# A change to a kernel

A Trainium2 kernel in raw Bass. Each change is traced through the code before it is run; then its result is given, and at the end why.

## The inputs

The reference program's inputs, by name, type and shape:

~~~text
x: float32 [1, 128, 256]
ctx_1024: float32 [1, 12544, 256]
mask_BxS2_ff1: float32 [1, 12544]
mask_BxSxS2_bk0: bool [1, 128, 12544]
L0_xattn_gamma_x: float32 [256]
L0_xattn_beta_x: float32 [256]
L0_xattn_gamma_l: float32 [256]
L0_xattn_beta_l: float32 [256]
L0_xattn_Wq: float32 [256, 512]
L0_xattn_Wkv: float32 [256, 1024]
L0_xattn_Wo: float32 [512, 256]
L0_attn_W_in: float32 [1024, 256]
L0_attn_conv_w: float32 [512, 1, 4]
L0_attn_conv_b: float32 [512]
L0_attn_A_log: float32 [512, 16]
L0_attn_D: float32 [512]
L0_attn_W_out: float32 [256, 512]
L0_ffn_shared_w1: float32 [256, 1024]
L0_ffn_shared_b1: float32 [1024]
L0_ffn_shared_w2: float32 [1024, 256]
L0_ffn_shared_b2: float32 [256]
L0_ffn_router_w: float32 [256, 8]
L0_ffn_router_b: float32 [8]
L0_ffn_exp_w1: float32 [8, 256, 1024]
L0_ffn_exp_b1: float32 [8, 1024]
L0_ffn_exp_w2: float32 [8, 1024, 256]
L0_ffn_exp_b2: float32 [8, 256]
L1_xattn_wq: float32 [256, 256]
L1_xattn_bq: float32 [256]
L1_xattn_wk: float32 [256, 256]
L1_xattn_bk: float32 [256]
L1_xattn_wv: float32 [256, 256]
L1_xattn_bv: float32 [256]
L1_attn_time_mix_k: float32 [1, 1, 256]
L1_attn_time_mix_v: float32 [1, 1, 256]
L1_attn_time_mix_r: float32 [1, 1, 256]
L1_attn_time_mix_g: float32 [1, 1, 256]
L1_attn_time_decay: float32 [16]
L1_attn_time_faaaa: float32 [16]
L1_attn_W_r: float32 [256, 256]
L1_attn_W_k: float32 [256, 256]
L1_attn_W_v: float32 [256, 256]
L1_attn_W_g: float32 [256, 256]
L1_attn_W_o: float32 [256, 256]
L1_attn_ln_w: float32 [256]
L1_attn_ln_b: float32 [256]
L1_ffn_W1: float32 [8, 256, 1024]
L1_ffn_b1: float32 [8, 1024]
L1_ffn_W2: float32 [8, 1024, 256]
L1_ffn_b2: float32 [8, 256]
L1_ffn_Wr: float32 [256, 8]
L1_ffn_br: float32 [8]
L2_xattn_ln_g: float32 [256]
L2_xattn_ln_b: float32 [256]
L2_xattn_w_in: float32 [1024, 256]
L2_xattn_wp_w1: float32 [128, 256]
L2_xattn_wp_b1: float32 [128]
L2_xattn_wp_ln_g: float32 [128]
L2_xattn_wp_ln_b: float32 [128]
L2_xattn_wp_w2: float32 [3, 128]
L2_xattn_wp_b2: float32 [3]
L2_xattn_w_out: float32 [256, 1024]
L2_xattn_b_out: float32 [256]
L2_attn_W_in: float32 [256, 1024]
L2_attn_W_conv: float32 [512, 1, 4]
L2_attn_b_conv: float32 [512]
L2_attn_W_xproj: float32 [512, 48]
L2_attn_W_dt: float32 [16, 512]
L2_attn_b_dt: float32 [512]
L2_attn_A_log: float32 [512, 16]
L2_attn_D: float32 [512]
L2_attn_W_out: float32 [512, 256]
L2_ffn_w1: float32 [256, 128]
L2_ffn_b1: float32 [128]
L2_ffn_w2: float32 [128, 8]
L2_ffn_b2: float32 [8]
L2_ffn_expert_W: float32 [8, 256, 256]
L2_ffn_expert_b: float32 [8, 256]
L3_attn_Wq: float32 [256, 256]
L3_attn_bq: float32 [256]
L3_attn_Wk: float32 [256, 256]
L3_attn_bk: float32 [256]
L3_attn_Wv: float32 [256, 256]
L3_attn_bv: float32 [256]
L3_ffn_W1: float32 [8, 256, 1024]
L3_ffn_b1: float32 [8, 1024]
L3_ffn_W2: float32 [8, 1024, 256]
L3_ffn_b2: float32 [8, 256]
~~~

## The kernel

This version passes the check below. Parts that the changes do not touch are left out, as marked.

~~~python
from contextlib import ExitStack
import numpy as np
import concourse.bass as bass
from concourse import mybir
P = 128
DIM = 256
DC = DIM // P
BANK = 512
EPS = 1e-5
ALU = mybir.AluOpType
ACT = mybir.ActivationFunctionType
AX = mybir.AxisListType
# ... lines 13 to 16 left out
TILES = 7
# ... lines 18 to 29 left out
class Stage:
# ... lines 31 to 36 left out
    def sb(self, name, shape, dt=F32):
        return self.memory.enter_context(self.nc.sbuf_tensor(f"{self.name}_{name}", shape, dt))
    def psum(self, name, banks=1):
        shape = [P, BANK] if banks == 1 else [P, banks, BANK]
        return self.memory.enter_context(self.nc.psum_tensor(f"{self.name}_{name}", shape, F32))
    def sem(self, name):
        if name not in self.sems:
            self.sems[name] = self.memory.enter_context(self.nc.semaphore(f"{self.name}_{name}"))
        return self.sems[name]
# ... lines 46 to 59 left out
    S.unstarted = []
def after(eng, sem, n):
    eng.wait_ge(sem, n + 1)
class Link:
    def __init__(self, eng, sem):
        self.eng, self.sem, self.n = eng, sem, 0
# ... lines 66 to 71 left out
        self.sem, self.total = sem, 0
# ... lines 73 to 75 left out
def run_ahead(eng, steps, first, both, second, started=False):
# ... lines 77 to 83 left out
def norm_vector(dve, link, S, tag, x, xn, w, rows=P):
# ... lines 85 to 92 left out
def norm_scalar(act, S, tag, w, rows=P):
    act.wait_ge(S.sem(tag + "_var"), 1)
    act.activation(w[:rows, 9:10], w[:rows, 8:9], ACT.Sqrt).then_inc(S.sem(tag + "_std"), 1)
def turn_tensor(pe, S, tag, xn, ps, ident, ready=None):
    pe.wait_ge(S.sem(ready or tag + "_xn"), 1)
    for c in range(DC):
        last = pe.transpose(ps[:, c * P:(c + 1) * P], xn[:, c * P:(c + 1) * P], ident[:, :])
# ... lines 100 to 124 left out
    act.activation(probs, probs, ACT.Exp, accum_out=w[:, 1:2]).then_inc(S.sem(tag + "_exp"), 1)
class ExpertWeights:
    def __init__(self, nc, name, pairs, depth=4, small=()):
        self.S, self.pairs, self.depth = Stage(nc, name + "w"), pairs, depth
        self.small, self.loads = {}, Loads(self.S.sem("small"))
        for key, shape, parts in small:
# ... lines 131 to 134 left out
        S, k = self.S, e % self.depth
# ... lines 136 to 143 left out
        for buffer, parts in self.small.values():
# ... lines 145 to 158 left out
        S, k, last = self.S, e % self.depth, None
# ... lines 160 to 168 left out
        S, last = self.S, None
# ... lines 170 to 175 left out
    def output(self, pe, e, hT, out, whole=True):
        S, k, last = self.S, e % self.depth, None
# ... lines 178 to 181 left out
        for f in range(8):
            last = pe.matmul(out, hT[:, f, :], self.w2[k][:, f, :], start=(whole and f == 0), stop=(whole and f == 7),
                             skip_group_check=not whole)
# ... lines 185 to 187 left out
        self.S = Stage(nc, name)
# ... lines 189 to 191 left out
        for buffer, pieces in self.buffers:
# ... lines 193 to 200 left out
def l3_attn(nc, A, R):
    H, HD = 16, 16
    R.experts = ExpertWeights(nc, "l3f", [(A["L3_ffn_W1"][e], A["L3_ffn_W2"][e]) for e in range(8)], small=[
        ("b1r", [64, P], [(slice(0, 64), A["L3_ffn_b1"].rearrange("e (f p) -> (e f) p", p=P))]),
        ("b2", [8, DIM], [(slice(0, 8), A["L3_ffn_b2"])])])
    with Stage(nc, "l3a") as S:
        w, bias = R.ahead.tensors()
# ... lines 208 to 210 left out
        pt, pqk, pv = S.psum("pt"), S.psum("pqk"), S.psum("pv")
# ... lines 212 to 229 left out
                dve.tensor_tensor(e[:, :], s[:, :], top[:, :], ALU.subtract).then_inc(S.sem("shifted"), 1)
# ... lines 231 to 241 left out
                act.wait_ge(S.sem("shifted"), 1)
# ... lines 243 to 263 left out
        steps = S.sb("steps", [P, 2, LIM])
# ... lines 265 to 269 left out
        pt, pm = S.psum("pt"), S.psum("pm")
        ph = [S.psum(f"ph{b}", 2) for b in range(2)]
        py = [S.psum(f"py{b}") for b in range(2)]
# ... lines 273 to 342 left out
class KeyStats:
# ... lines 344 to 347 left out
    def __init__(self, nc, S, A, R, mem, rows):
        def sb(name, shape, dt=F32):
            return mem.enter_context(nc.sbuf_tensor(f"{S.name}_stats_{name}", shape, dt))
        self.total, self.minus = [sb(n, [P, R.keys // P]) for n in ("total", "minus")]
        self.junk = [sb(f"junk{t}", [P, DIM]) for t in range(self.BY_SCALAR)]
        self.S, self.R, self.M = S, R, R.keys // CHUNK
# ... lines 354 to 361 left out
        self.bank = mem.enter_context(nc.psum_tensor(f"{S.name}_stats_bank", [P, BANK], F32))
    def sem(self, n):
        return self.S.sem("stats_" + n)
# ... lines 365 to 379 left out
    def squares_about_mean(self, act, m):
# ... lines 381 to 392 left out
        for t in range(self.BY_SCALAR):
            last = act.activation(self.junk[t][:, :], self.raw[b][:, t, :], ACT.Square,
                                  bias=self.minus[:, first + t:first + t + 1],
# ... lines 396 to 398 left out
        at = self.pieces[k]
        last = at.stop // TILES
# ... lines 401 to 414 left out
        at = self.pieces[k]
# ... lines 416 to 418 left out
        at = self.pieces[k]
# ... lines 420 to 422 left out
        at = self.pieces[k]
# ... lines 424 to 431 left out
        at = self.pieces[k]
# ... lines 433 to 437 left out
        self.S = S
# ... lines 439 to 443 left out
        self.rs = [S.sb(f"max_rs{b}", [P, MAX_CHUNK]) for b in range(2)]
        self.cs = [S.sb(f"max_cs{b}", [P, 2, MAX_CHUNK]) for b in range(2)]
    def sem(self, n):
        return self.S.counted("max_" + n)
# ... lines 448 to 456 left out
def rotated_keys(nc, S, A, R, qb, w_k, bias_k, other, top, chunks, seed, loads):
    nc = S.nc
    steps = R.keys // MAX_CHUNK // 2
    raw, rs, cs = loads.raw, loads.rs, loads.cs
# ... lines 461 to 463 left out
    HEADS = 4
    with ExitStack() as mem:
        def sb(name, shape, dt=F32):
            return mem.enter_context(nc.sbuf_tensor(f"{S.name}_max_{name}", shape, dt))
        def ps(name, banks=1):
            shape = [P, BANK] if banks == 1 else [P, banks, BANK]
            return mem.enter_context(nc.psum_tensor(f"{S.name}_max_{name}", shape, F32))
# ... lines 471 to 479 left out
        psc = ps("ps", HEADS)
        sem = lambda n: S.counted("max_" + n)
        number = lambda b, i: 2 * i + b
        with nc.Block() as block:
# ... lines 484 to 587 left out
            def _(act):
                def other_keys(b, i, c):
# ... lines 590 to 592 left out
                    act.activation(k1[b][:, c, :], p1[:, 0:MAX_CHUNK], ACT.Identity,
                                   bias=bias1[:, c:c + 1]).then_inc(sem("k1_read"), 1)
# ... lines 595 to 623 left out
            def _(pe):
                def project(out, w, b, cols, x):
# ... lines 626 to 629 left out
                def block_of_keys(b, i, p):
# ... lines 631 to 636 left out
                    project(pa[p], w_k, b, slice(p * P, (p + 1) * P), xin).then_inc(sem("a_proj"), 1)
                def other_keys(b, i, c):
# ... lines 639 to 641 left out
                    project(p1, w1, b, slice(c * P, (c + 1) * P), raw).then_inc(sem("k1_proj"), 1)
                def scores(b, i, p):
                    after(pe, sem(f"kb{b}"), 2 * i + p + 1)
                    after(pe, sem(f"copied{1 - p}"), 2 * number(b, i) + 2 * p)
                    for ab in range(2):
                        for hh in range(HEADS):
                            rows = slice(32 * hh, 32 * hh + 32)
                            last = pe.matmul(psc[:, hh, 0:MAX_CHUNK], qb[rows, 2 * ab + p, :], kb[b][rows, 2 * ab + p, :],
                                             start=(ab == 0), stop=(ab == 1))
                    last.then_inc(sem(f"scored{b}"), 1)
# ... lines 652 to 668 left out
            def _(pool):
# ... lines 670 to 675 left out
                def combine(b, i, p):
# ... lines 677 to 682 left out
                    pool.tensor_tensor(kf[b][:, p, :], terms[p][:, 0, :], terms[p][:, 1, :], ALU.subtract).then_inc(
                        sem(f"differences{p}"), 1)
                    pool.tensor_tensor(kf[b][:, 2 + p, :], terms[p][:, 2, :], terms[p][:, 3, :], ALU.add).then_inc(
                        sem(f"sums{p}"), 1)
# ... lines 687 to 701 left out
        g, ab, to = head_rows(n)
# ... lines 703 to 705 left out
        g, ab, to = head_rows(n)
# ... lines 707 to 714 left out
        self.S, self.rows, self.qT, self.copies = S, rows, qT, copies
# ... lines 716 to 740 left out
class KeyChunks:
    def __init__(self, nc, S, A, R, mem, heads, kc, kt_src, v_src, project, masks):
        def sb(name, shape, dt=F32):
            return mem.enter_context(nc.sbuf_tensor(f"{S.name}_att_{name}", shape, dt))
        self.S, self.masks, self.wide = S, masks, heads == 8
# ... lines 746 to 751 left out
        self.kt = [sb(f"kt{b}", [P, kc, CHUNK]) if self.wide else sb(f"kt{b}", [STACK + 3, 16, CHUNK], BF16)
                   for b in range(2)]
        self.kt_count = 16 * 4 if self.wide else 16 * len(PARTS_OF_K)
        self.vin = [sb(f"vin{b}", [P, DC, CHUNK] if project else [P, TILES, DIM]) for b in range(2)]
        if masks == "query_key":
            self.mq = [sb(f"mq{b}", [P, CHUNK], U8) for b in range(2)]
            self.mask_src = A["mask_qk"].rearrange("q (n k) -> n q k", k=CHUNK)
    def load(self, sp, b, i):
        sem = lambda n: self.S.counted("att_" + n)
        n = i * 2 + b
        if self.wide:
            heads_apart(sp, self.kt[b], self.kt_src[bass.ds(n, 1)].squeeze(0), sem(f"kt{b}"))
        else:
            parts_to_rows(sp, self.kt[b], self.kt_src[bass.ds(n, 1)].squeeze(0), PARTS_OF_K, sem(f"kt{b}"))
        sp.dma_start(self.vin[b][:, :, :], self.v_src[bass.ds(n, 1)].squeeze(0)).then_inc(sem(f"vin{b}"), 16)
        if self.masks == "query_key":
            sp.dma_start(self.mq[b][:, :], self.mask_src[bass.ds(n, 1)].squeeze(0)).then_inc(sem(f"mq{b}"), 16)
def attend(nc, S, R, heads, per_chunk, q, chunks, w_v, bias_v, top, masks, O, sums, last_tile=None, side=None):
    nc = S.nc
    wide = heads == 8
    vd = DIM // heads * (2 if wide else 1)
    steps = R.keys // CHUNK // 2
    octets = heads // 8
    mem = ExitStack()
    project = w_v is not None
    kt, vin, kt_count = chunks.kt, chunks.vin, chunks.kt_count
    with mem:
# ... lines 779 to 788 stand in the diff
            rs = sb("rs", [P, 2 * TILES])
        if masks == "query_key":
            mq = chunks.mq
# ... lines 792 to 798 stand in the diff
        pv = [mem.enter_context(nc.psum_tensor(f"{S.name}_att_pv{b}", [P, BANK], F32)) for b in range(2)]
        sem = lambda n: S.counted("att_" + n)
# ... lines 801 to 806 stand in the diff
        def tile_counts(i, t):
            return t % 2, i * vuses + t // 2
        def weighed(i, t, o):
            if wide or o:
                return sem(f"weighed{t % 2}"), i * vuses + t // 2
            return sem("weighed_first"), i * per_body + t
        def weighed_before(i, t, o):
            if wide or o == 0:
                return weighed(i, t, o)
            return sem(f"weighed{(t + 1) % 2}"), i * vuses + (t + 1) // 2
        with nc.Block() as block:
            @block.sync
            def _(sp):
                if not wide:
                    for b in range(2):
                        sp.dma_start(kt[b][STACK:STACK + 3, :, :], R.ones_row.unsqueeze(0).broadcast_to(
# ... lines 823 to 825 left out
                side.load(sp, 0)
                with sp.Fori(0, steps - 1) as i:
                    for b in range(2):
                        side.load(sp, 2 * i + b + 1)
                        done, n = weighed(i, TILES * (b + 1) - 1, octets - 1)
                        after(sp, done, n + 1)
                        if not project:
                            after(sp, sem(f"v_copied{b}"), i + 1)
                        if masks == "query_key":
                            after(sp, sem(f"mb{b}"), i + 1)
                        chunks.load(sp, b, i + 1)
                        side.spill(sp, i, b)
                for b in range(2):
                    if b == 0:
                        side.load(sp, 2 * (steps - 1) + b + 1)
                    side.spill(sp, steps - 1, b)
                side.finish(sp, steps)
            @block.vector
            def _(dve):
                if wide:
                    dve.tensor_copy(top_wide[:, :, :], top[:, :].unsqueeze(2).broadcast_to([P, heads, P])).then_inc(
                        S.sem("top_wide"), 1)
                dve.memset(zl[:, :], 0.0)
                if wide:
                    dve.memset(sums[:, :, :], 0.0)
                else:
                    for b in range(2):
                        dve.memset(v[b][:, :, vd:vd + 1], 1.0)
                dve.memset(zr[:, :], 0.0).then_inc(S.sem("constants"), 1)
                dve.wait_ge(S.sem("constants"), 1)
                if wide:
                    dve.wait_ge(S.sem("tops_made"), 1)
                    dve.tensor_copy(tops[:, :, :], psc[1][:, :, :].rearrange("p a (b q) -> p (a b) q", q=P)).then_inc(
                        S.sem("tops"), 1)
                    dve.wait_ge(S.sem("tops"), 1)
                else:
# ... lines 862 to 956 stand in the diff
                    shift.tensor(pe)
                if not wide:
                    pe.wait_ge(S.sem("ones_rows"), 32)
                def clear():
                    pe.wait_ge(S.sem("constants"), 1)
                    pe.matmul(O[:, :], zl[:, :], zr[:, :], start=True, stop=True)
                def values(i, t):
                    b, s = t // TILES, t % TILES
                    vb, j = tile_counts(i, t)
                    after(pe, sem(f"vin{b}"), (i + 1) * 16)
                    after(pe, sem(f"v{vb}"), j)
                    for d in range(DC):
                        last = pe.matmul(pv[vb][:, 0:heads * vd], vin[b][:, d, s * P:(s + 1) * P], w_v[:, d, :],
                                         start=(d == 0), stop=(d == DC - 1))
                    last.then_inc(sem(f"v_proj{vb}"), 1)
                def scores(i, t, o, keys=None):
                    b, s = t // TILES, t % TILES
                    u, j = octet_counts(i, t, o)
                    if o == 0 and s == 0 and keys is None:
                        after(pe, sem(f"kt{b}"), (i + 1) * kt_count)
                        if masks == "query_key":
                            after(pe, sem(f"mb{b}"), i + 1)
                    after(pe, sem(f"shifted{u}" if wide else f"probs{u}"), j)
                    if wide:
                        for c in range(4):
                            for g in range(2):
                                rows = slice(64 * g, 64 * g + 64)
                                lhs = kt[b][rows, c, s * P:(s + 1) * P] if keys is None else keys[rows, c, :]
                                last = pe.matmul(psc[u][:, g, c * P:(c + 1) * P], lhs, q[rows, c, :], start=(c == 0),
                                                 stop=(c == 3), skip_group_check=True)
                    for half in range(0 if wide else 2):
                        h0 = 8 * o + 4 * half
                        for k in range(4):
                            h = h0 + k
                            out = psc[u][:, half, k * P:(k + 1) * P]
                            if not wide:
                                last = pe.matmul(out, kt[b][:, h, s * P:(s + 1) * P], q.rows[:, h, :], start=(k == 0),
                                                 stop=(masks != "query_key" and k == 3), skip_group_check=True)
                        if masks == "query_key":
                            last = pe.matmul(psc[u][:, half, :].rearrange("p (k q) -> p k q", k=4),
                                             mb[b][:, s * P:(s + 1) * P],
                                             R.neg_big[:, :].unsqueeze(1).broadcast_to([P, 4, P]),
                                             start=False, stop=True, skip_group_check=True)
                    last.then_inc(sem(f"scores{u}"), 1)
                def weigh(i, t, o, vals=None):
                    u, j = octet_counts(i, t, o)
                    vb, jv = tile_counts(i, t)
# ... lines 1004 to 1010 stand in the diff
                            out = O[64 * (h % 2):64 * (h % 2) + vd, (h // 2) * P:(h // 2 + 1) * P]
                            lhs = vv[:, h, :]
# ... lines 1013 to 1019 stand in the diff
                    pe.wait_ge(S.sem("top_wide"), 1)
                    for h in range(heads):
                        last = pe.matmul(psc[1][:, h % 2, (h // 2) * P:(h // 2 + 1) * P], top_wide[:, h, :],
                                         R.ident[:, :], start=True, stop=True)
                    last.then_inc(S.sem("tops_made"), 1)
                else:
# ... lines 1026 to 1061 stand in the diff
LATE_STEPS, EARLY_STEPS = (0, 0, 2, 2, 3, 3), (5, 5, 7, 7, 9, 9, 10, 10, 12, 12)
GAP_STEP, TOP_PAIR, SPLIT_STEP, FACTOR_PAIR = 4, 6, 7, 9
class SplitKeys:
    def __init__(self, nc, S, A, R, mem, src=None, halves=False, spare=None):
        def sb(name, shape, dt=F32):
            return mem.enter_context(nc.sbuf_tensor(f"{S.name}_side_{name}", shape, dt))
        self.S, self.per_chunk = S, 2 if halves else 1
        if spare is None:
            self.xin, self.rest = sb("xin", [P, DC, CHUNK]), sb("rest", [P, DC, CHUNK])
            self.kp = [sb(f"kp{b}", [P, 3, DC, CHUNK], BF16) for b in range(self.per_chunk)]
        else:
            self.xin, self.rest, part = spare.room_for_splitting()
            self.kp = [part]
        self.kf = self.xin
        self.src = (A["ctxT"].rearrange("(c p) k -> c p k", p=P) if src is None else src).rearrange(
            "c p (n k) -> n p c k", k=CHUNK)
        self.dst = R.KS.rearrange("c p (n k) -> n p c k", k=CHUNK)
    def sem(self, n):
        return self.S.counted("side_" + n)
    def load(self, sp, m):
        after(sp, self.sem("rest"), self.per_chunk * m)
        sp.sem_inc(self.S.sem("side_begun"), 1)
        sp.dma_start(self.xin[:, :, :], self.src[bass.ds(m, 1)].squeeze(0)).then_inc(self.sem("xin"), 16)
    def spill(self, sp, i, b):
# ... lines 1086 to 1088 left out
        sp.dma_start(self.dst[bass.ds(m, 1)].squeeze(0), self.parts(b).rearrange(
# ... lines 1090 to 1092 left out
    def high(self, act, i, b, c):
        m = 2 * i + b
        if c == 0:
            if len(self.kp) == 2:
                after(act, self.sem(f"spilled{b}"), i * 16)
            else:
                after(act, self.sem(f"spilled{1 - b}"), (i + b) * 16)
            after(act, self.sem("xin"), (m + 1) * 16)
        act.activation(self.parts(b)[:, 0, c, :], self.kf[:, c, :], ACT.Copy).then_inc(self.sem("high"), 1)
# ... lines 1102 to 1104 left out
    def middle_half(self, act, i, b, c):
        after(act, self.sem("rest"), 2 * (2 * i + b) + c + 1)
        act.activation(self.parts(b)[:, 1, c, :], self.rest[:, c, :], ACT.Copy).then_inc(self.sem("middle"), 1)
    def rest_half(self, dve, i, b, c):
        m = 2 * i + b
        after(dve, self.sem("high"), 2 * m + c + 1)
        after(dve, self.sem("low"), 2 * m)
        dve.tensor_tensor(self.rest[:, c, :], self.kf[:, c, :], self.parts(b)[:, 0, c, :], ALU.subtract).then_inc(
            self.sem("rest"), 1)
    def low_half(self, dve, i, b, c):
        after(dve, self.sem("middle"), 2 * (2 * i + b) + c + 1)
        parts = self.parts(b)
        dve.tensor_tensor(parts[:, 2, c, :], self.rest[:, c, :], parts[:, 1, c, :], ALU.subtract).then_inc(
            self.sem("low"), 1)
    def subtract(self, pool, i, b):
        m = 2 * i + b
        parts = self.parts(b)
        after(pool, self.sem("high"), (m + 1) * DC)
        after(pool, self.sem("low"), m)
        pool.tensor_tensor(self.rest[:, :, :], self.kf[:, :, :], parts[:, 0], ALU.subtract).then_inc(
            self.sem("rest"), 1)
        after(pool, self.sem("middle"), m + 1)
        pool.tensor_tensor(parts[:, 2], self.rest[:, :, :], parts[:, 1], ALU.subtract).then_inc(
            self.sem("low"), 1)
# ... lines 1129 to 1136 left out
        self.high = sb("first_high", [P, DC, CHUNK], BF16)
        self.vin, self.mrow = sb("first_vin", [P, DC * CHUNK]), sb("first_mrow", [P, CHUNK])
# ... lines 1139 to 1143 left out
class Heads16:
    def __init__(self, nc, S, A, R, masks):
        self.nc, self.S, self.A, self.R, self.keyed = nc, S, A, R, masks == "key"
        first = R.first
        self.high, self.kt = [first.high], [first.kt]
# ... lines 1149 to 1159 left out
    def allocate(self, mem, q_rows, proj):
        nc, S = self.nc, self.S
        def sb(name, shape, dt=F32):
            return mem.enter_context(nc.sbuf_tensor(f"{S.name}_{name}", shape, dt))
# ... lines 1164 to 1173 left out
        self.ring = [mem.enter_context(nc.psum_tensor(f"{S.name}_ring{u}", [P, BANK], F32)) for u in range(3)]
        self.pm = [mem.enter_context(nc.psum_tensor(f"{S.name}_pm{u}", [P, 2, BANK], F32)) for u in range(2)]
    def sem(self, n):
        return self.S.counted("fl_" + n)
    def load_high(self, sp, i, b):
        src, sem = self.high_src[bass.ds(i * 2 + b, 1)].squeeze(0), self.sem(f"high{b}")
        sp.dma_start(self.high[b][:, :, 0:SPLIT], src[:, :, 0:SPLIT]).then_inc(sem, 16)
        sp.dma_start(self.high[b][64:P, :, SPLIT:], src[0:64, :, SPLIT:]).then_inc(sem, 16)
        sp.dma_start(self.high[b][0:64, :, SPLIT:], src[64:P, :, SPLIT:]).then_inc(sem, 16)
    def load_values(self, sp, i, b):
        sp.dma_start(self.vin[b][:, :, :], self.v_src[bass.ds(i * 2 + b, 1)].squeeze(0)).then_inc(
            self.sem(f"vin{b}"), 16)
    def load_mask(self, sp, i, b):
# ... lines 1187 to 1189 left out
        else:
            sp.dma_start(self.mq[b][:, :], src).then_inc(self.sem(f"mq{b}"), 16)
# ... lines 1192 to 1204 left out
    def run(self, lead, q, qb, qb_turned, O, bias):
        nc, S, R, keyed, sem, q_rows = self.nc, self.S, self.R, self.keyed, self.sem, self.q_rows
        H = 16
        C = R.keys // CHUNK
        steps = C // 2
        units = 16
        high, vin, kt, mrow = self.high, self.vin, self.kt, self.mrow
# ... lines 1212 to 1216 left out
        def bodies(eng, body, unrolled=False):
# ... lines 1218 to 1243 left out
        taken, filled, weighed = [S.sem(f"fl_{n}") for n in ("taken", "filled", "weighed")]
# ... lines 1245 to 1249 left out
        with mem:
            def sb(name, shape, dt=F32):
                return mem.enter_context(nc.sbuf_tensor(f"{S.name}_{name}", shape, dt))
# ... lines 1253 to 1265 left out
            with nc.Block() as block:
                @block.sync
                def _(sp):
# ... lines 1269 to 1283 left out
                    def body(i, b):
                        m = 2 * i + b
                        i1, b1 = ahead(i, b, 1)
                        i2, b2 = ahead(i, b, 2)
                        if exists(i, b, 2):
                            after(sp, sem("max_read"), units * (m + 1))
                            sp.sem_inc(S.sem("high_begun"), 1)
                            self.load_high(sp, i2, b2)
                            self.load_mask(sp, i2, b2)
                        if exists(i, b, 1):
                            if keyed:
                                after(sp, filled, N * m + full.index(("values", TILES - 1)) + 1)
                            else:
                                after(sp, sem(f"v{b1}"), i1)
                            sp.sem_inc(S.sem("values_begun"), 1)
                            self.load_values(sp, i1, b1)
                            after(sp, weighed, PAIRS * m + 2)
                            sp.sem_inc(S.sem("stack_begun"), 1)
                            self.load_stack(sp, i1, b1)
                            top_to_rows(i1, b1)
                    bodies(sp, body)
                @block.vector
                def _(dve):
# ... lines 1307 to 1354 left out
                    def body(i, b):
                        m = 2 * i + b
                        i1, b1 = ahead(i, b, 1)
                        after(dve, weighed, PAIRS * m + 1)
                        after(dve, taken, N * m + full.index(("factors", 0)) + 1)
                        dve.tensor_tensor(O[:, :], O[:, :], F[:, :], ALU.mult).then_inc(sem("rescaled"), 1)
                        if not keyed and exists(i, b, 1):
                            mask_tiles(i1, b1)
                        for j in range(PAIRS):
                            if j == GAP_STEP and exists(i, b, 1):
                                after(dve, sem("max_read"), units * (m + 2))
                                dve.tensor_tensor(gap[:, :], top[b][:, :], top[b1][:, :], ALU.subtract).then_inc(
                                    sem("gap"), 1)
                            if j == GAP_STEP and not keyed and exists(i, b, 2):
                                mask_bias(*ahead(i, b, 2))
                            for unit in unit_list(i, b, j):
                                maximum(*unit)
                            if j == SPLIT_STEP and exists(i, b, 1):
                                at = full.index(("values", TOP_PAIR // 2 + 1) if keyed else ("top", 0))
                                split_top(i1, b1, N * (m + 1) + at + 1)
# ... lines 1375 to 1389 left out
                def _(act):
# ... lines 1391 to 1393 left out
                    def quad(i, b, n, at):
# ... lines 1395 to 1398 left out
                        into, scores = pt[n % 4][:, :, :], ring[at % 3][:, :].rearrange("p (k q) -> p k q", q=P)
                        if keyed:
                            act.sem_inc(S.sem("exps_begun"), 1)
                            ins = act.activation(into, scores, ACT.Exp,
                                                 bias=R.mask_col[:, bass.ds(m * TILES + n // 4, 1)])
                        else:
                            ins = act.activation(into, scores, ACT.Exp)
                        ins.then_inc(taken, 1)
                    def values(b, t, bank):
                        return act.activation(v[b][:, t, :, 0:16], bank[:, 0:DIM].rearrange("p (h d) -> p h d", h=H),
                                              ACT.Copy)
# ... lines 1410 to 1417 left out
                    def body(i, b):
                        m = 2 * i + b
                        i1, b1 = ahead(i, b, 1)
                        for at, (kind, n) in enumerate(full if exists(i, b, 1) else short):
                            if kind == "quad":
                                quad(i, b, n, at)
                            if kind == "quad" and n == 2 * FACTOR_PAIR - 3 and exists(i, b, 1):
                                after(act, sem("gap"), m + 1)
                                act.activation(fac[:, :, :], gap[:, :].unsqueeze(2).broadcast_to([P, H, 32]),
                                               ACT.Exp).then_inc(sem("fac"), 1)
                            if kind != "quad":
                                after(act, filled, N * (m + 1) + at + 1)
                            if kind == "values":
                                copied = values(b if n else b1, n, ring[at % 3])
                            has_top = exists(i, b, 1) and (kind == "top" or (kind == "values" and n == TOP_PAIR // 2 + 1))
                            if has_top:
                                after(act, sem("split"), m + 1)
                                top_rows(ring[at % 3])
                            elif kind == "values":
                                copied.then_inc(taken, 1)
                            if kind == "factors":
                                after(act, sem("rescaled"), m + 1)
                                act.activation(F[:, :], ring[at % 3][:, :], ACT.Copy).then_inc(taken, 1)
# ... lines 1441 to 1443 left out
                def _(pe):
# ... lines 1445 to 1478 left out
                    def quad(i, b, n, bank):
                        t = n // 4
                        for k in range(4):
                            h = 4 * (n % 4) + k
                            last = pe.matmul(bank[:, k * P:(k + 1) * P], kt[b][:, h, t * P:(t + 1) * P],
                                             q_rows[b][:, h, :], start=(k == 0), stop=(keyed and k == 3),
                                             skip_group_check=True)
# ... lines 1486 to 1518 left out
                    def weigh(i, b, j):
                        m = 2 * i + b
                        after(pe, taken, N * (m + 1) + place(i, b, ("quad", 2 * j + 1)) + 1)
                        if j == 0:
                            if not keyed:
                                after(pe, sem(f"v{b}"), i + 1)
                            after(pe, sem("rescaled"), m + 1)
                        for n in (2 * j, 2 * j + 1):
                            for k in range(4):
                                last = pe.matmul(O[32 * k:32 * k + 17, n % 4 * P:(n % 4 + 1) * P],
                                                 v[b][:, n // 4, 4 * (n % 4) + k, :], pt[n % 4][:, k, :], start=False,
                                                 stop=False, skip_group_check=True)
                        last.then_inc(weighed, 1)
# ... lines 1532 to 1549 left out
                    def body(i, b):
                        i1, b1 = ahead(i, b, 1)
                        for j in range(PAIRS):
                            if j + 1 < PAIRS:
                                group(i, b, j + 1)
                            elif exists(i, b, 1):
                                group(i1, b1, 0)
                            for unit in unit_list(i, b, j):
                                max_unit(*unit)
                            weigh(i, b, j)
# ... lines 1560 to 1565 left out
                def _(pool):
# ... lines 1567 to 1576 left out
                    if not keyed:
# ... lines 1578 to 1583 left out
                        def body(i, b):
                            if exists(i, b, 1):
                                after(pool, weighed, PAIRS * (2 * i + b) + 1)
                                copy_values(*ahead(i, b, 1))
                        bodies(pool, body)
def l3_xattn(nc, A, R):
    H = 16
    R.ahead = AheadWeights(nc, "l3aw", [
        ("w", [P, DC, 3 * DIM], [((slice(None), slice(None), slice(n * DIM, (n + 1) * DIM)), by_rows(A[f"L3_attn_{name}"]))
                                 for n, name in enumerate(("Wq", "Wk", "Wv"))]),
        ("bias", [P, 3 * DIM], [((slice(None), slice(n * DIM, (n + 1) * DIM)), A[f"L3_attn_{name}"].partition_broadcast(P))
                                for n, name in enumerate(("bq", "bk", "bv"))])])
    with R.heads_last.S as S:
# ... lines 1597 to 1600 left out
        R.ident16 = S.sb("ident16", [P, P], BF16)
# ... lines 1602 to 1604 left out
        with ExitStack() as keep:
            heads = R.heads_last
# ... lines 1607 to 1658 left out
def l1_xattn(nc, A, R):
    H = 16
    R.folded = FoldedKeys(nc, A, R.first.vin)
    R.early = DecayWeights(nc, A)
    with R.heads.S as S:
# ... lines 1664 to 1673 left out
        heads = R.heads
        heads.allocate(keep, q_rows, w[:, 1, :, :])
        q = QueryRows(nc, S, keep, q_rows, qT, DC)
        pt, pq, _ = heads.ring
# ... lines 1678 to 1722 left out
def l0_xattn(nc, A, R):
    H, HD, KC = 8, 64, 4
    INNER = H * HD
    R.ahead = AheadWeights(nc, "l0aw", [("w_in", [P, DC, 1024], [(slice(None), by_rows(A["L0_attn_W_in"]))])])
    with Stage(nc, "l0x") as S:
# ... lines 1728 to 1731 left out
        bias_k, bias_v = S.sb("bias_k", [P, KC]), S.sb("bias_v", [P, INNER])
# ... lines 1733 to 1737 left out
        with ExitStack() as mem:
            def sb(name, shape, dt=F32):
                return mem.enter_context(nc.sbuf_tensor(f"l0x_{name}", shape, dt))
# ... lines 1741 to 1746 left out
            pt, pq, pk, pv = [mem.enter_context(nc.psum_tensor(f"l0x_p{n}", [P, BANK], F32)) for n in range(4)]
# ... lines 1748 to 1901 left out
                    pool.wait_ge(S.sem("masks"), 32)
# ... lines 1903 to 1906 left out
        sums = S.sb("sums", [P, H, P])
        with ExitStack() as mem:
# ... lines 1909 to 1911 left out
            side = SplitKeys(nc, S, A, R, mem, R.K1, halves=True)
            attend(nc, S, R, H, 2, q, chunks, wv, bias_v, top, None, O, sums, last_tile=(kl, vl), side=side)
        with ExitStack() as mem:
            def sb(name, shape, dt=F32):
                return mem.enter_context(nc.sbuf_tensor(f"l0x_{name}", shape, dt))
# ... lines 1917 to 1957 left out
def l2_xattn(nc, A, R):
# ... lines 1959 to 1962 left out
    steps = R.keys // CHUNK // 2
    folded = R.folded
    w, bias = folded.w, folded.bias
    with Stage(nc, "l2x") as S:
# ... lines 1967 to 1982 left out
        with ExitStack() as mem:
            def sb(name, shape, dt=F32):
                return mem.enter_context(nc.sbuf_tensor(f"l2x_{name}", shape, dt))
# ... lines 1986 to 2004 left out
            heads = lambda ap: ap.rearrange("p a (b d) -> p (a b) d", d=P)
            src = A["ctxT"].rearrange("(c p) (n k) -> n p c k", p=P, k=CHUNK)
            rs = sb("rs", [P, 2 * TILES])
            side = SplitKeys(nc, S, A, R, mem, spare=R.first)
# ... lines 2009 to 2024 left out
            with nc.Block() as block:
# ... lines 2026 to 2083 left out
                        dve.tensor_copy(rs[:, :], R.rs[:, bass.ds(i * 2 * TILES, 2 * TILES)]).then_inc(S.counted("rs"), 1)
# ... lines 2085 to 2190 left out
                    dve.wait_ge(S.sem("shifted"), 1)
# ... lines 2192 to 2234 left out
                def _(pe):
                    def project(i, b, turn=False):
# ... lines 2237 to 2355 left out
                    pe.matmul(shift_out, cbT[:, :], rows[:, :], start=True, stop=True).then_inc(S.sem("shifted"), 1)
# ... lines 2357 to 2371 left out
        last = dve.tensor_scalar(xc[:, c, :], pad[:, c, 0:P], taps[:, c, 0:1], None, ALU.mult)
# ... lines 2373 to 2379 left out
        last = dve.tensor_scalar(xc[:, c, :], xc[:, c, :], bias[:, c:c + 1], None, ALU.add)
# ... lines 2381 to 2396 left out
def mamba(nc, A, R, name, weights, selective, experts=None):
    N3 = 16 + 2 * STATES
    with Stage(nc, name) as S:
# ... lines 2400 to 2418 left out
        pt, pi, pg, po = S.psum("pt"), S.psum("pi"), S.psum("pg"), S.psum("po")
        pd, py = S.psum("pd"), S.psum("py")
        loads = Loads(S.sem("loads"))
        with S.nc.Block() as block:
# ... lines 2423 to 2443 left out
            def _(dve):
# ... lines 2445 to 2468 left out
                wide = lambda ap: ap.unsqueeze(1).broadcast_to([P, STATES, P])
# ... lines 2470 to 2487 left out
                        dve.wait_ge(S.sem("summed"), c - 1)
# ... lines 2489 to 2500 left out
                dve.wait_ge(S.sem("summed"), IC)
                sums = py[:, :].rearrange("p (c t) -> p c t", c=IC)
# ... lines 2503 to 2560 left out
                    last.then_inc(S.sem("summed"), 1)
# ... lines 2562 to 2566 left out
    R.experts = ExpertWeights(nc, "l0f", [(A["L0_ffn_shared_w1"], A["L0_ffn_shared_w2"])] + [
        (A["L0_ffn_exp_w1"][e], A["L0_ffn_exp_w2"][e]) for e in range(8)], small=[
        ("b1r", [72, P], [(slice(0, 64), A["L0_ffn_exp_b1"].rearrange("e (f p) -> (e f) p", p=P)),
                          (slice(64, 72), A["L0_ffn_shared_b1"].rearrange("(f p) -> f p", p=P))]),
        ("b2", [8, DIM], [(slice(0, 8), A["L0_ffn_exp_b2"])]),
        ("b2s", [P, DIM], [(slice(0, P), A["L0_ffn_shared_b2"].partition_broadcast(P))]),
# ... lines 2573 to 2577 left out
    R.routed = RoutedWeights(nc, A)
    R.ahead = AheadWeights(nc, "l2aw", [("w_in", [P, DC, 1024], [(slice(None), by_rows(A["L2_attn_W_in"]))])])
# ... lines 2580 to 2584 left out
        self.S, self.A, self.H = Stage(nc, "l1a"), A, 16
        S = self.S
# ... lines 2587 to 2610 left out
        S = self.S
# ... lines 2612 to 2618 left out
        S = self.S
# ... lines 2620 to 2622 left out
        S, H = self.S, self.H
# ... lines 2624 to 2637 left out
    S = E.S
# ... lines 2639 to 2651 left out
        pt, prk, pvg, po = psum("pt"), psum("prk"), psum("pvg"), psum("po")
        pa = psum("pa", 4)
        R.experts = X = ExpertWeights(nc, "l1f", [(A["L1_ffn_W1"][e], A["L1_ffn_W2"][e]) for e in range(8)], small=[
            ("b1r", [64, P], [(slice(0, 64), A["L1_ffn_b1"].rearrange("e (f p) -> (e f) p", p=P))]),
            ("b2", [8, DIM], [(slice(0, 8), A["L1_ffn_b2"])]),
            ("wr", [P, DC, 8], [(slice(0, P), by_rows(A["L1_ffn_Wr"]))]),
            ("br", [P, 8], [(slice(0, P), A["L1_ffn_br"].partition_broadcast(P))])])
# ... lines 2659 to 3141 left out
        def sb(name, shape, dt=F32):
            return memory.enter_context(nc.sbuf_tensor(name, shape, dt))
# ... lines 3144 to 3202 left out
~~~

## The check

Each version is built for the chip and then run in the instruction-level simulator with its race detector on. The run must end, and the outputs must be finite and agree with the reference within bounds. A version can fail by a data race, a semaphore race, a deadlock, NaN or inf, wrong values, a read of memory that it has not written, or a refusal by the build. The simulator fills memory that was never written with NaN and refuses most reads of bytes that still belong to an earlier tile.

## Change 1, to the kernel above

~~~diff
--- before.py
+++ after.py
@@ -779,10 +779,10 @@
         def sb(name, shape, dt=F32):
             return mem.enter_context(nc.sbuf_tensor(f"{S.name}_att_{name}", shape, dt))
         if wide:
-            v = [sb(f"v{b}", [P, heads, vd]) for b in range(2)]
+            v = [sb(f"v{b}", [P, heads, vd]) for b in range(4)]
         else:
             v = [sb(f"v{b}", [P, heads, vd + 1]) for b in range(2)]
-        pt = [sb(f"pt{b}", [P, 8, P]) for b in range(2)]
+        pt = [sb(f"pt{b}", [P, 8, P]) for b in range(4)]
         zl, zr = sb("zl", [P, P]), sb("zr", [P, BANK])
         first_exp = sb("first_exp", [P, 1])
         if project:
@@ -792,7 +792,7 @@
             mb = [sb(f"mb{b}", [P, CHUNK], BF16) for b in range(2)]
         if wide:
             tops = sb("tops", [P, heads, P])
-            top_wide = sb("top_wide", [P, heads, P])
+            top_wide = pt[3]
         else:
             shift = TopRows(nc, S, mem, R, top, heads, q.rows[STACK:STACK + 3].rearrange("n h q -> n (h q)"))
         psc = [mem.enter_context(nc.psum_tensor(f"{S.name}_att_ps{b}", [P, 2, BANK], F32)) for b in range(2)]
@@ -801,6 +801,8 @@
         per_body = 2 * TILES
         uses = per_body * octets // 2
         vuses = per_body // 2
+        def buffer(i, t):
+            return (i * per_body + t) % 4
         def octet_counts(i, t, o):
             k = t * octets + o
             return k % 2, i * uses + k // 2
@@ -862,95 +864,79 @@
                     shift.vector(dve)
                 def subtract(i, t):
                     u, j = octet_counts(i, t, 0)
+                    at = buffer(i, t)
                     after(dve, sem(f"scores{u}"), j + 1)
-                    after(dve, *weighed(i, t, 0))
-                    after(dve, sem(f"summed{u}"), j)
-                    dve.tensor_tensor(pt[u][:, :, :], psc[u][:, :, :].rearrange("p a (b q) -> p (a b) q", q=P),
+                    if j >= 2:
+                        after(dve, sem(f"weighed{u}"), j - 1)
+                        after(dve, sem(f"summed{u}"), j - 1)
+                    dve.tensor_tensor(pt[at][:, :, :], psc[u][:, :, :].rearrange("p a (b q) -> p (a b) q", q=P),
                                       tops[:, :, :], ALU.subtract).then_inc(sem(f"shifted{u}"), 1)
                 def weights_sum(i, t):
                     u, j = octet_counts(i, t, 0)
                     after(dve, sem(f"probs{u}"), j + 1)
                     after(dve, sem(f"summed{1 - u}"), j + (1 if u else 0))
-                    dve.tensor_tensor(sums[:, :, :], sums[:, :, :], pt[u][:, :, :], ALU.add).then_inc(
+                    dve.tensor_tensor(sums[:, :, :], sums[:, :, :], pt[buffer(i, t)][:, :, :], ALU.add).then_inc(
                         sem(f"summed{u}"), 1)
                 def tile(i, t):
-                    b, s = t // TILES, t % TILES
                     vb, j = tile_counts(i, t)
-                    if masks == "query_key" and s == 0:
-                        after(dve, sem(f"mq{b}"), (i + 1) * 16)
-                        after(dve, sem(f"chunk_used{b}"), i)
-                        dve.tensor_scalar(mb[b][:, :], mq[b][:, :], -1.0, 1.0, ALU.mult, ALU.add).then_inc(
-                            sem(f"mb{b}"), 1)
-                    after(dve, sem(f"weighed{vb}"), j)
-                    if project:
-                        after(dve, sem(f"v_proj{vb}"), j + 1)
-                        dve.scalar_tensor_tensor(v[vb][:, :, 0:vd],
-                                                 pv[vb][:, 0:heads * vd].rearrange("p (h d) -> p h d", h=heads),
-                                                 rs[:, t:t + 1], bias_v[:, :].rearrange("p (h d) -> p h d", h=heads),
-                                                 ALU.mult, ALU.add).then_inc(sem(f"v{vb}"), 1)
-                    else:
-                        after(dve, sem(f"vin{b}"), (i + 1) * 16)
-                        dve.tensor_copy(v[vb][:, :, 0:vd],
-                                        vin[b][:, s, :].rearrange("p (h d) -> p h d", h=heads)).then_inc(
-                            sem(f"v{vb}"), 1)
-                        if s == TILES - 1:
-                            after(dve, sem(f"v{vb}"), j + 1)
-                            dve.sem_inc(sem(f"v_copied{b}"), 1)
-                with dve.Fori(0, steps) as i:
-                    if project:
-                        dve.sem_inc(S.sem("values_begun"), 1)
-                        dve.tensor_copy(rs[:, :], R.rs[:, bass.ds(i * per_body, per_body)]).then_inc(sem("rs"), 1)
-                        after(dve, sem("rs"), i + 1)
-                    for t in range(per_body):
-                        tile(i, t)
-                        if wide:
-                            subtract(i, t)
-                        if wide and t:
-                            weights_sum(i, t - 1)
-                        s = t % TILES
-                        if s in (3, 5):
-                            side.rest_half(dve, i, t // TILES, (s - 3) // 2)
-                        if s == 5:
-                            side.low_half(dve, i, t // TILES, 0)
-                        if t == TILES:
-                            side.low_half(dve, i, 0, 1)
-                    if wide:
-                        weights_sum(i, per_body - 1)
+                    if j >= 2:
+                        after(dve, sem(f"weighed{vb}"), j - 1)
+                    after(dve, sem(f"v_proj{vb}"), j + 1)
+                    dve.scalar_tensor_tensor(v[buffer(i, t)][:, :, :],
+                                             pv[vb][:, 0:heads * vd].rearrange("p (h d) -> p h d", h=heads),
+                                             rs[:, t:t + 1], bias_v[:, :].rearrange("p (h d) -> p h d", h=heads),
+                                             ALU.mult, ALU.add).then_inc(sem(f"v{vb}"), 1)
+                def beside(i, t):
+                    s = t % TILES
+                    if s in (3, 5):
+                        side.rest_half(dve, i, t // TILES, (s - 3) // 2)
+                    if s == 5:
+                        side.low_half(dve, i, t // TILES, 0)
+                    if t == TILES:
+                        side.low_half(dve, i, 0, 1)
+                dve.wait_ge(S.sem("counts_started"), 1)
+                for i in range(steps):
+                    dve.sem_inc(S.sem("values_begun"), 1)
+                    dve.tensor_copy(rs[:, :], R.rs[:, i * per_body:(i + 1) * per_body]).then_inc(sem("rs"), 1)
+                    after(dve, sem("rs"), i + 1)
+                    for t in range(0, per_body, 2):
+                        two = (t, t + 1)
+                        for n in two:
+                            subtract(i, n)
+                        for n in two:
+                            tile(i, n)
+                        for n in two:
+                            if n >= 2:
+                                weights_sum(i, n - 2)
+                            elif i:
+                                weights_sum(i - 1, per_body - 2 + n)
+                        for n in two:
+                            beside(i, n)
                     side.low_half(dve, i, 1, 1)
-                if last_tile:
-                    subtract(steps, 0)
-                    weights_sum(steps, 0)
+                for n in (per_body - 2, per_body - 1):
+                    weights_sum(steps - 1, n)
+                subtract(steps, 0)
+                weights_sum(steps, 0)
             @block.scalar
             def _(act):
-                def exps(i, t, o):
-                    u, j = octet_counts(i, t, o)
-                    if wide:
-                        after(act, sem(f"shifted{u}"), j + 1)
-                        act.activation(pt[u][:, :, :], pt[u][:, :, :], ACT.Exp).then_inc(sem(f"probs{u}"), 1)
-                        return
-                    after(act, sem(f"scores{u}"), j + 1)
-                    after(act, *weighed_before(i, t, o))
-                    if masks == "key":
-                        act.sem_inc(S.sem("exps_begun"), 1)
-                        tile_ap = R.mask_col[:, bass.ds(i * per_body + t, 1)]
-                        ins = act.activation(pt[u][:, :, :], psc[u][:, :, :].rearrange("p a (b q) -> p (a b) q", q=P),
-                                             ACT.Exp, bias=tile_ap)
-                    else:
-                        ins = act.activation(pt[u][:, :, :], psc[u][:, :, :].rearrange("p a (b q) -> p (a b) q", q=P),
-                                             ACT.Exp)
-                    ins.then_inc(sem(f"probs{u}"), 1)
+                def exps(i, t):
+                    u, j = octet_counts(i, t, 0)
+                    into = pt[buffer(i, t)]
+                    after(act, sem(f"shifted{u}"), j + 1)
+                    act.activation(into[:, :, :], into[:, :, :], ACT.Exp).then_inc(sem(f"probs{u}"), 1)
                 act.activation(first_exp[:, :], R.ident[:, 0:1], ACT.Exp)
-                with act.Fori(0, steps) as i:
-                    for t in range(per_body):
-                        for o in range(octets):
-                            exps(i, t, o)
-                        s = t % TILES
-                        if s in (2, 4):
-                            side.high(act, i, t // TILES, s // 2 - 1)
-                        if s in (4, 6):
-                            side.middle_half(act, i, t // TILES, s // 2 - 2)
-                if last_tile:
-                    exps(steps, 0, 0)
+                act.wait_ge(S.sem("counts_started"), 1)
+                for i in range(steps):
+                    for t in range(0, per_body, 2):
+                        exps(i, t)
+                        exps(i, t + 1)
+                        for n in (t, t + 1):
+                            s = n % TILES
+                            if s in (2, 4):
+                                side.high(act, i, n // TILES, s // 2 - 1)
+                            if s in (4, 6):
+                                side.middle_half(act, i, n // TILES, s // 2 - 2)
+                exps(steps, 0)
             @block.tensor
             def _(pe):
                 if not wide:
@@ -1004,7 +990,7 @@
                     after(pe, sem(f"probs{u}"), j + 1)
                     if vals is None:
                         after(pe, sem(f"v{vb}"), jv + 1)
-                    vv = v[vb] if vals is None else vals
+                    vv = v[buffer(i, t)] if vals is None else vals
                     for k in range(8):
                         h = 8 * o + k
                         if wide:
@@ -1013,7 +999,7 @@
                         else:
                             out = O[32 * (h % 4):32 * (h % 4) + vd + 1, (h // 4) * P:(h // 4 + 1) * P]
                             lhs = vv[:, h, :]
-                        last = pe.matmul(out, lhs, pt[u][:, h // 2 + 4 * (h % 2) if wide else k, :], start=False, stop=False, skip_group_check=True)
+                        last = pe.matmul(out, lhs, pt[buffer(i, t)][:, h // 2 + 4 * (h % 2), :], start=False, stop=False, skip_group_check=True)
                     done, n = weighed(i, t, o)
                     last.then_inc(done, 1)
                 if wide:
@@ -1026,36 +1012,33 @@
                     shift.wait(pe)
                     q.wait(pe)
                 order = [(t, o) for t in range(per_body) for o in range(octets)]
-                def start(i, t, o, last_body):
-                    scores(i, t, o)
-                    if project and o == 0:
-                        if t + 1 < per_body:
-                            values(i, t + 1)
-                        elif not last_body:
-                            values(i + 1, 0)
-                def body(i, last_body):
-                    for n, (t, o) in enumerate(order):
-                        if n + 1 < len(order):
-                            start(i, *order[n + 1], last_body)
-                        elif not last_body:
-                            start(i + 1, *order[0], False)
-                        weigh(i, t, o)
-                if project:
-                    values(0, 0)
-                start(0, 0, 0, steps == 1)
+                def begin(i, t):
+                    for n in (t, t + 1):
+                        scores(i, n, 0)
+                    for n in (t, t + 1):
+                        values(i, n)
+                pe.wait_ge(S.sem("counts_started"), 1)
+                scores(0, 0, 0)
+                values(0, 0)
+                values(0, 1)
                 clear()
-                if wide:
-                    pe.wait_ge(S.sem("tops"), 1)
-                if steps > 1:
-                    with pe.Fori(0, steps - 1) as i:
-                        body(i, False)
-                body(steps - 1, True)
+                pe.wait_ge(S.sem("tops"), 1)
+                scores(0, 1, 0)
+                for i in range(steps):
+                    for t in range(0, per_body, 2):
+                        if t + 2 < per_body:
+                            begin(i, t + 2)
+                        elif i + 1 < steps:
+                            begin(i + 1, 0)
+                        for n in (t, t + 1):
+                            weigh(i, n, 0)
                 if last_tile:
                     scores(steps, 0, 0, keys=last_tile[0])
                     weigh(steps, 0, 0, vals=last_tile[1])
             @block.gpsimd
             def _(pool):
                 start_counts(pool, S)
+                pool.sem_inc(S.sem("counts_started"), 1)
 SPLIT = CHUNK // 2
 PAIRS = 2 * TILES
 AHEAD_UNITS = 10
~~~

### Trace

1. The hunks, in order.
 - Allocation: wide `v` goes from 2 to 4 buffers and `pt` from 2 to 4. `top_wide` becomes `pt[3]`.
 - New `buffer(i, t) = (i * per_body + t) % 4`.
 - Vector: Fori becomes a Python loop over pairs of tiles. Waits on `weighed`/`summed` become `j - 1` and only for `j >= 2`. The sum runs two tiles late. The mask and unprojected branches are gone, and a wait on `counts_started` is added.
 - Scalar: `exps` in pairs, side work after each pair, Python loop.
 - Tensor: `weigh` reads `v[buffer]` and `pt[buffer]`. `begin` issues two scores and two values ahead, and the prologue is rewritten.
 - Gpsimd: `pool.sem_inc(S.sem("counts_started"), 1)` after `start_counts`.

2. Constants. The printed call passes H = 8, w_v = wv, masks None and a last tile, so wide and project hold. Then octets = 1, per_body = 14, uses = vuses = 7 and vd = 64. With n = 14i + t, `octet_counts` gives u = n % 2 and j = n // 2, since 14 is even. So buffer = n % 4 = 2(j % 2) + u, continuous across steps: (0,13) gets 1, (1,0) gets 2, (1,2) gets 0. `weigh` drops the non-wide index. The 16-head stages printed go through `Heads16`; any other caller of `attend` is not printed.

3. Space. `v` grows by 2 x 8*64*4 = 4096 bytes a partition, `pt` by 2 x 4096 = 8192, and the old `top_wide` gives back 4096: net 8192 bytes. The other buffers of the stage and of the prefetching objects are largely left out, so no total can be formed. This remains a residual risk. PSUM allocations do not change.

4. Does `pt[3]` as `top_wide` collide? It is [P, 8, P] F32 in both roles. The vector engine writes it and increments `top_wide`; the tensor engine waits, reads it for psc[1], and increments `tops_made`. The vector engine runs `dve.wait_ge(S.sem("tops_made"), 1)` before any tile. The next write is `subtract(0, 3)`, the first with n % 4 = 3. Write and reads are complete by that wait. The name is bound after `pt`, so it exists.

5. psc[1] at the start: the tops sit there until the copy into `tops`. `scores(0, 0, 0)` writes psc[0], other banks. `scores(0, 1, 0)`, the first score into psc[1], comes after `pe.wait_ge(S.sem("tops"), 1)`. That semaphore is on the copy itself, so no bank is shared in time.

6. Reuse of `pt`. `subtract` of tile n overwrites tile n-4, which has the same u and index j-2. `after(dve, sem(f"weighed{u}"), j - 1)` means j-1 completed weighs, indices 0 to j-2, so n-4 is included. At n = 4: u = 0, j = 2, one weigh, tile 0. The same count on `summed{u}` covers the sum's read of that buffer. The sum itself waited for `probs`, so the scalar engine's in-place write is covered too. For j = 0 and 1 the four buffers are fresh, with pt[3] settled above. Middle trip (1,0): n = 14, j = 7, buffer 2; six weighs of u = 0 reach index 5, tile 10, which held buffer 2. Last: n = 14*steps, the same formula.

7. Reuse of `v`: `tile` has the same j - 1 count on `weighed{vb}`, with vb = u. `weigh` waits `v{vb}` at jv + 1 and reads the same `buffer(i, t)`. The write fills all 64 columns. Its operands are one PSUM tensor, an SBUF [P,1] scalar and an SBUF tensor; the Trainium skill's limit of one PSUM tensor input for VectorE is kept.

8. psc and pv reuse under the longer look-ahead. `scores(n)` waits `shifted{u}` for j increments, so tile n-2 has been read out of psc[u]. `values(n)` waits `v{vb}` for j, so pv[vb] has been read out. Reads of `psc[u]` or `pv[u]` by the vector engine overlap matmuls only in the banks of the other `psc` and `pv` buffers or in O. The Trainium skill says a collision needs the same bank and quadrant; these differ.

9. Does the new order deadlock at the start? Tensor: scores 0, values 0, 1, clear, scores 1, then begin(2): scores 2 (shifted 0), scores 3 (shifted 1), values 2 (v 0), values 3 (v 1), then weigh 0, 1. Vector: subtract 0, 1; tile 0, 1; subtract 2, 3 with no buffer wait; tile 2, 3; sums 0, 1; subtract 4 needs weigh 0, issued before begin(4) finishes. Every wait points to something issued earlier.

10. Step boundary. begin(i+1, 0) is issued before weigh(i, 12) and needs chunk 0 of i+1. The sync queue loads that after weigh(i, 6), already past. begin(i, 6) takes scores of tile 7 and chunk 1 of step i, loaded after weigh(i-1, 13), issued right after begin(i, 0). Could a chunk load overwrite keys still read? Scores and values of tiles 6 and 13 precede their weighs on the tensor queue, and the skill page on TensorE has matmuls complete in program order. `weighed` therefore covers them.

11. Side work in pairs. Scalar: high at tiles 2 and 4, middle at 4 and 6; then 9, 11 and 11, 13. Vector: rest at 3 and 5, low c0 at 5, low c1 at 7; then 10, 12, 12 and the step's end. Pair (4,5): high c1 and middle c0 follow exps 5, whose subtract is already issued; rest c1 and low c0 wait for them. Pair (6,7): middle c1 needs rest c1 from pair (4,5). Pair (12,13): rest c1 needs high c1 from pair (10,11); the final `low_half(i, 1, 1)` needs middle c1 after exps 13. The sync queue's `side.load(2i+1)` waits for rest of (i,0), long before tile 9. No cycle appears; `spill`'s wait lines are partly left out.

12. Sums. Step 0's first pair sums nothing; then 0, 1, and so on. Tiles 12 and 13 are summed in the next step's first pair, or after the loop for the last step. Each tile appears once. The cross wait holds: u = 0 needs j of summed1, u = 1 needs j+1 of summed0, so the read-modify-write of `sums` is chained. The last tile needs 7*steps of summed1, all present.

13. `rs` is overwritten per step while earlier `tile` calls read it on the same engine. Sums and side work lie between, and the skill describes VectorE as strict FIFO, the next operation starting only once the pipe empties. The copy's own read is guarded by `after(dve, sem("rs"), i + 1)`. The static slice equals the old one.

14. Count start: skipped waits could let increments run beside the pool's initial ones. All three compute engines now wait `counts_started` before their first counted increment. The pool's increment follows `start_counts`, whose body is left out, and the pool waits on nothing in the printed lines. The new `S.sem` name has one increment and waits of 1, so no other increment can meet them.

15. Weighing: no fault followed through. The riskiest new access is the overwriting of `pt[buffer]` four tiles later, with pt[3] first serving as `top_wide`; `after(dve, sem(f"weighed{u}"), j - 1)` with its `summed` twin, and the `tops_made` wait, close it. What remains is 8 KiB of unseen space and unseen helper lines. The forecast is a pass.

Verdict before the run: it passes the check (chance of passing: 83 in 100).

### Result

The version passed the check. It also gave the right result on a Trainium2 chip.

## Why change 1 passed

A near version failed with a semaphore race:

~~~text
SemaphoreRace: Activation (I-2600) increments semaphore 207:l0x_att_probs0 from 2 to 3 and is not ordered after PE (I-2973)'s wait for it >= 2, which can be met by Pool (I-5225) (incremented it to 1) and also by this update: on hardware the wait may pass after either.
~~~

From that version to this one:

~~~diff
--- before.py
+++ after.py
@@ -895,4 +895,5 @@
                     if t == TILES:
                         side.low_half(dve, i, 0, 1)
+                dve.wait_ge(S.sem("counts_started"), 1)
                 for i in range(steps):
                     dve.sem_inc(S.sem("values_begun"), 1)
@@ -925,4 +926,5 @@
                     act.activation(into[:, :, :], into[:, :, :], ACT.Exp).then_inc(sem(f"probs{u}"), 1)
                 act.activation(first_exp[:, :], R.ident[:, 0:1], ACT.Exp)
+                act.wait_ge(S.sem("counts_started"), 1)
                 for i in range(steps):
                     for t in range(0, per_body, 2):
@@ -1016,4 +1018,5 @@
                     for n in (t, t + 1):
                         values(i, n)
+                pe.wait_ge(S.sem("counts_started"), 1)
                 scores(0, 0, 0)
                 values(0, 0)
@@ -1036,4 +1039,5 @@
             def _(pool):
                 start_counts(pool, S)
+                pool.sem_inc(S.sem("counts_started"), 1)
 SPLIT = CHUNK // 2
 PAIRS = 2 * TILES
~~~

The place where it could most easily have broken is the start of the counted semaphores. `after` waits for n + 1, and the near version's message shows Pool supplying the extra 1.

In the passing kernel `subtract` ran `after(dve, *weighed(i, t, 0))` on every tile. Tile 0 thus waited for Pool's 1. Tile 2 waited for weigh 0, so its exp, the second on `probs0`, came after PE's wait for 2.

The change skips that wait for j below 2. Tile 2's exp can now run before PE has passed `weigh(0, 0, 0)`, whose wait is `probs0` >= 2. With Pool unordered, two exps alone could make 2, as could Pool plus one exp. The near version's message names the update from 2 to 3, PE's wait for 2 and Pool's increment; that the update is tile 2's exp is likely, by the count.

`pool.sem_inc(S.sem("counts_started"), 1)` and the three waits are all that differ. They put Pool's 1 first, and Activation's increments follow in queue order, so only the first exp brings the value to 2. The rule, that an increment a wait did not count must not be able to stand in for one it did, comes from the message.

Buffer reuse holds separately by `after(dve, sem(f"weighed{u}"), j - 1)` and its `summed` twin.

The trace in hindsight. Step 14 decided it: skipped waits could let increments run beside Pool's, and `counts_started` closes that. It gave no counts; they are Pool 1, tile 0's exp 2, tile 2's exp 3, against PE's wait for 2.

Step 13 is false in "the next operation starting only once the pipe empties": the Trainium skill's VectorE page says a next operation that is not held starts earlier. The `rs` rewrite was therefore closed by a wrong statement.

The recounts in steps 3, 6, 10 and 12 stand. The build settles step 3's open space total. Step 14 relied on the left-out body of `start_counts`; the near message confirms its increment on `probs0`. Step 11's left-out `spill` lines caused no failure in this run.

To carry over. When deeper buffering drops first-trip waits on semaphores that another engine starts at 1, check that each increment a wait does not count is still ordered after that wait, or after this start and the other increments it counts: a later increment may otherwise stand in for the start in a wait.
